# Row-gather buffering in the three attention layers: buffer and semaphore rotation across Pool, ScalarE and TensorE

A Trainium2 kernel in raw Bass, reviewed for correctness before it was run.

## The reference

~~~python
import numpy as np
import jax
import jax.numpy as jnp
def _softmax(x, axis=-1):
    return jax.nn.softmax(x, axis=axis)
def _gelu(x):
    return jax.nn.gelu(x, approximate=True)
def _silu(x):
    return jax.nn.silu(x)
def _sigmoid(x):
    return jax.nn.sigmoid(x)
def _layernorm(x, axis=-1, eps=1e-05):
    m = jnp.mean(x, axis=axis, keepdims=True)
    v = jnp.var(x, axis=axis, keepdims=True)
    return (x - m) / jnp.sqrt(v + eps)
def _scatter_add(tgt, idx, src, axis=0):
    return tgt.at[idx].add(src)
def _segment_sum(src, seg, n):
    return jax.ops.segment_sum(src, seg, n)
kernel_name = 'mk_gnn_resnorm_d4_gnn_r32_88ebed'
def setup_inputs(seed: int=0):
    np.random.seed(seed)
    _w = jnp.asarray
    def _rec_inputs():
        import jax
        import jax.numpy as jnp
        _gk = jax.random.key(seed)
        x = -0.0005121 + 1.001 * jax.random.normal(jax.random.fold_in(_gk, 1), (3125, 32), jnp.float32)
        src = jax.random.randint(jax.random.fold_in(_gk, 2), (100000,), 0, 3125, jnp.int32)
        dst = jax.random.randint(jax.random.fold_in(_gk, 3), (100000,), 0, 3125, jnp.int32)
        _o = jnp.argsort(dst, stable=True)
        src = src[_o]
        dst = dst[_o]
        edge_attr_4 = 0.000398945 + 1.00003 * jax.random.normal(jax.random.fold_in(_gk, 12), (100000, 4), jnp.float32)
        return (x, src, dst, edge_attr_4)
    x, src, dst, edge_attr_4 = _rec_inputs()
    def _L0_gnn_setup():
        import jax, jax.numpy as jnp
        import numpy as np
        N_NODES = 3125
        N_EDGES = 50000
        IN_DIM = 32
        HID = 64
        OUT_DIM = 32
        EDGE_DIM = 4
        key = jax.random.key(seed)
        ks = jax.random.split(key, 12)
        x = jax.random.normal(ks[0], (N_NODES, IN_DIM), dtype=jnp.float32)
        edge_index = jax.random.randint(ks[1], (2, N_EDGES), 0, N_NODES, dtype=jnp.int32)
        edge_attr = jax.random.normal(ks[2], (N_EDGES, EDGE_DIM), dtype=jnp.float32)
        def lin(k, fan_in, fan_out):
            kw, kb = jax.random.split(k)
            bound = 1.0 / np.sqrt(fan_in)
            W = jax.random.uniform(kw, (fan_in, fan_out), minval=-bound, maxval=bound, dtype=jnp.float32)
            b = jax.random.uniform(kb, (fan_out,), minval=-bound, maxval=bound, dtype=jnp.float32)
            return (W, b)
        W1, b1 = lin(ks[3], 2 * IN_DIM, HID)
        W2, b2 = lin(ks[4], HID, 2 * HID)
        W3, b3 = lin(ks[5], 2 * HID, HID)
        W4, b4 = lin(ks[6], HID, OUT_DIM)
        return {'x': x, 'edge_index': edge_index, 'edge_attr': edge_attr, 'W1': W1, 'b1': b1, 'W2': W2, 'b2': b2, 'W3': W3, 'b3': b3, 'W4': W4, 'b4': b4}
    _L0_gnn_all = _L0_gnn_setup()
    _L0_gnn_in = {k: v for k, v in _L0_gnn_all.items() if k in ('W1', 'b1', 'W2', 'b2', 'W3', 'b3', 'W4', 'b4')}
    del _L0_gnn_all
    def _L1_gnn_setup():
        import jax, jax.numpy as jnp
        import numpy as np
        NUM_NODES = 3125
        EMB_DIM = 32
        NUM_EDGES = 50000
        key = jax.random.key(seed)
        k1, k2 = jax.random.split(key)
        edge_index = jax.random.randint(k1, (2, NUM_EDGES), 0, NUM_NODES, dtype=jnp.int64)
        embedding_weight = jax.random.normal(k2, (NUM_NODES, EMB_DIM), dtype=jnp.float32)
        return {'edge_index': edge_index, 'embedding_weight': embedding_weight}
    _L1_gnn_all = _L1_gnn_setup()
    _L1_gnn_in = {k: v for k, v in _L1_gnn_all.items() if k in ()}
    del _L1_gnn_all
    def _L2_gnn_setup():
        import jax, jax.numpy as jnp
        import numpy as np
        N_NODES = 3125
        key = jax.random.key(seed)
        k1, k2, k3, k4 = jax.random.split(key, 4)
        features = jax.random.normal(k1, (N_NODES, 32), dtype=jnp.float32)
        src = jax.random.randint(k2, (50000,), 0, N_NODES, dtype=jnp.int64)
        dst = jax.random.randint(k3, (50000,), 0, N_NODES, dtype=jnp.int64)
        weight = jax.random.normal(k4, (32, 32), dtype=jnp.float32) * (1.0 / np.sqrt(32.0))
        bias = jnp.zeros((32,), dtype=jnp.float32)
        return {'features': features, 'src': src, 'dst': dst, 'weight': weight, 'bias': bias}
    _L2_gnn_all = _L2_gnn_setup()
    _L2_gnn_in = {k: v for k, v in _L2_gnn_all.items() if k in ('weight', 'bias')}
    del _L2_gnn_all
    def _L3_gnn_setup():
        import jax, jax.numpy as jnp
        import numpy as np
        N_NODES = 3125
        N_EDGES = 50000
        HEADS = 8
        CH = 32
        def _gatv2(x, src, dst, Wl, Wr, att, bias):
            H, C = att.shape
            xl = (x @ Wl).reshape(-1, H, C)
            xr = (x @ Wr).reshape(-1, H, C)
            e = jax.nn.leaky_relu(xl[src] + xr[dst], 0.2)
            logits = jnp.einsum('ehc,hc->eh', e, att)
            m = jax.ops.segment_max(logits, dst, num_segments=N_NODES)
            p = jnp.exp(logits - m[dst])
            denom = jax.ops.segment_sum(p, dst, num_segments=N_NODES)
            alpha = p / denom[dst]
            out = jax.ops.segment_sum(alpha[:, :, None] * xl[src], dst, num_segments=N_NODES)
            return out.mean(axis=1) + bias
        def _bn(x, gamma, beta):
            mu = x.mean(axis=0)
            var = jnp.mean((x - mu) ** 2, axis=0)
            return (x - mu) * jax.lax.rsqrt(var + 1e-05) * gamma + beta
        key = jax.random.key(seed)
        ks = jax.random.split(key, 32)
        d = {'patch_embs': jax.random.normal(ks[0], (N_NODES, CH), dtype=jnp.float32), 'edge_index': jax.random.randint(ks[1], (2, N_EDGES), 0, N_NODES, dtype=jnp.int64 if jax.config.read('jax_enable_x64') else jnp.int32), 'edge_attr': jax.random.normal(ks[2], (N_EDGES, 4), dtype=jnp.float32)}
        s = 1.0 / np.sqrt(CH)
        for i, k0 in zip((1, 2, 3), (3, 10, 17)):
            d[f'Wl{i}'] = jax.random.normal(ks[k0 + 0], (CH, HEADS * CH), dtype=jnp.float32) * s
            d[f'Wr{i}'] = jax.random.normal(ks[k0 + 1], (CH, HEADS * CH), dtype=jnp.float32) * s
            d[f'att{i}'] = jax.random.normal(ks[k0 + 2], (HEADS, CH), dtype=jnp.float32) * s
            d[f'b{i}'] = jnp.zeros((CH,), dtype=jnp.float32)
            d[f'g{i}'] = jnp.ones((CH,), dtype=jnp.float32)
            d[f'be{i}'] = jnp.zeros((CH,), dtype=jnp.float32)
        return d
    _L3_gnn_all = _L3_gnn_setup()
    _L3_gnn_in = {k: v for k, v in _L3_gnn_all.items() if k in ('Wl1', 'Wr1', 'att1', 'b1', 'g1', 'be1', 'Wl2', 'Wr2', 'att2', 'b2', 'g2', 'be2', 'Wl3', 'Wr3', 'att3', 'b3', 'g3', 'be3')}
    del _L3_gnn_all
    return {'x': x, 'src': src, 'dst': dst, 'edge_attr_4': edge_attr_4, 'L0_gnn_W1': _L0_gnn_in['W1'], 'L0_gnn_b1': _L0_gnn_in['b1'], 'L0_gnn_W2': _L0_gnn_in['W2'], 'L0_gnn_b2': _L0_gnn_in['b2'], 'L0_gnn_W3': _L0_gnn_in['W3'], 'L0_gnn_b3': _L0_gnn_in['b3'], 'L0_gnn_W4': _L0_gnn_in['W4'], 'L0_gnn_b4': _L0_gnn_in['b4'], 'L2_gnn_weight': _L2_gnn_in['weight'], 'L2_gnn_bias': _L2_gnn_in['bias'], 'L3_gnn_Wl1': _L3_gnn_in['Wl1'], 'L3_gnn_Wr1': _L3_gnn_in['Wr1'], 'L3_gnn_att1': _L3_gnn_in['att1'], 'L3_gnn_b1': _L3_gnn_in['b1'], 'L3_gnn_g1': _L3_gnn_in['g1'], 'L3_gnn_be1': _L3_gnn_in['be1'], 'L3_gnn_Wl2': _L3_gnn_in['Wl2'], 'L3_gnn_Wr2': _L3_gnn_in['Wr2'], 'L3_gnn_att2': _L3_gnn_in['att2'], 'L3_gnn_b2': _L3_gnn_in['b2'], 'L3_gnn_g2': _L3_gnn_in['g2'], 'L3_gnn_be2': _L3_gnn_in['be2'], 'L3_gnn_Wl3': _L3_gnn_in['Wl3'], 'L3_gnn_Wr3': _L3_gnn_in['Wr3'], 'L3_gnn_att3': _L3_gnn_in['att3'], 'L3_gnn_b3': _L3_gnn_in['b3'], 'L3_gnn_g3': _L3_gnn_in['g3'], 'L3_gnn_be3': _L3_gnn_in['be3']}
def reference(x, src, dst, edge_attr_4, L0_gnn_W1, L0_gnn_b1, L0_gnn_W2, L0_gnn_b2, L0_gnn_W3, L0_gnn_b3, L0_gnn_W4, L0_gnn_b4, L2_gnn_weight, L2_gnn_bias, L3_gnn_Wl1, L3_gnn_Wr1, L3_gnn_att1, L3_gnn_b1, L3_gnn_g1, L3_gnn_be1, L3_gnn_Wl2, L3_gnn_Wr2, L3_gnn_att2, L3_gnn_b2, L3_gnn_g2, L3_gnn_be2, L3_gnn_Wl3, L3_gnn_Wr3, L3_gnn_att3, L3_gnn_b3, L3_gnn_g3, L3_gnn_be3):
    import jax
    import jax.numpy as jnp
    def _L0_gnn_ref(x, edge_index, edge_attr, W1, b1, W2, b2, W3, b3, W4, b4):
        import jax, jax.numpy as jnp
        import numpy as np
        N_NODES = 3125
        N_EDGES = 50000
        IN_DIM = 32
        HID = 64
        OUT_DIM = 32
        EDGE_DIM = 4
        j_idx = edge_index[0]
        i_idx = edge_index[1]
        x_j = x[j_idx]
        x_i = x[i_idx]
        msg = jnp.concatenate([x_i, x_j - x_i], axis=-1)
        h = jax.nn.relu(msg @ W1 + b1)
        h = jax.nn.relu(h @ W2 + b2)
        h = jax.nn.relu(h @ W3 + b3)
        m = h @ W4 + b4
        s = jax.ops.segment_sum(m, i_idx, num_segments=N_NODES)
        cnt = jax.ops.segment_sum(jnp.ones((m.shape[0],), m.dtype), i_idx, num_segments=N_NODES)
        return s / jnp.maximum(cnt, 1.0)[:, None]
    def _L1_gnn_ref(edge_index, embedding_weight):
        import jax, jax.numpy as jnp
        import numpy as np
        NUM_NODES = 3125
        EMB_DIM = 32
        NUM_EDGES = 50000
        row, col = (edge_index[0], edge_index[1])
        n = embedding_weight.shape[0]
        ones = jnp.ones(row.shape[0], dtype=embedding_weight.dtype)
        deg = jax.ops.segment_sum(ones, col, num_segments=n)
        deg_inv_sqrt = jnp.where(deg > 0, jax.lax.rsqrt(jnp.maximum(deg, 1.0)), 0.0)
        norm = deg_inv_sqrt[row] * deg_inv_sqrt[col]
        msgs = embedding_weight[row] * norm[:, None]
        out = jax.ops.segment_sum(msgs, col, num_segments=n)
        return out
    def _L2_gnn_ref(features, src, dst, weight, bias):
        import jax, jax.numpy as jnp
        import numpy as np
        N_NODES = 3125
        n = features.shape[0]
        ones = jnp.ones(src.shape[0], dtype=features.dtype)
        deg_out = jax.ops.segment_sum(ones, src, num_segments=n)
        deg_in = jax.ops.segment_sum(ones, dst, num_segments=n)
        norm_src = jax.lax.rsqrt(jnp.maximum(deg_out, 1.0))
        norm_dst = jax.lax.rsqrt(jnp.maximum(deg_in, 1.0))
        h = features * norm_src[:, None]
        msgs = h[src]
        agg = jax.ops.segment_sum(msgs, dst, num_segments=n)
        agg = agg * norm_dst[:, None]
        out = agg @ weight + bias
        return jax.nn.relu(out)
    def _L3_gnn_ref(patch_embs, edge_index, edge_attr, Wl1, Wr1, att1, b1, g1, be1, Wl2, Wr2, att2, b2, g2, be2, Wl3, Wr3, att3, b3, g3, be3):
        import jax, jax.numpy as jnp
        import numpy as np
        N_NODES = 3125
        N_EDGES = 50000
        HEADS = 8
        CH = 32
        def _gatv2(x, src, dst, Wl, Wr, att, bias):
            H, C = att.shape
            xl = (x @ Wl).reshape(-1, H, C)
            xr = (x @ Wr).reshape(-1, H, C)
            e = jax.nn.leaky_relu(xl[src] + xr[dst], 0.2)
            logits = jnp.einsum('ehc,hc->eh', e, att)
            m = jax.ops.segment_max(logits, dst, num_segments=N_NODES)
            p = jnp.exp(logits - m[dst])
            denom = jax.ops.segment_sum(p, dst, num_segments=N_NODES)
            alpha = p / denom[dst]
            out = jax.ops.segment_sum(alpha[:, :, None] * xl[src], dst, num_segments=N_NODES)
            return out.mean(axis=1) + bias
        def _bn(x, gamma, beta):
            mu = x.mean(axis=0)
            var = jnp.mean((x - mu) ** 2, axis=0)
            return (x - mu) * jax.lax.rsqrt(var + 1e-05) * gamma + beta
        loop = jnp.arange(N_NODES, dtype=edge_index.dtype)
        src = jnp.concatenate([edge_index[0], loop])
        dst = jnp.concatenate([edge_index[1], loop])
        x = patch_embs
        x = _bn(jax.nn.leaky_relu(_gatv2(x, src, dst, Wl1, Wr1, att1, b1), 0.01) + x, g1, be1)
        x = _bn(jax.nn.leaky_relu(_gatv2(x, src, dst, Wl2, Wr2, att2, b2), 0.01) + x, g2, be2)
        x = _bn(_gatv2(x, src, dst, Wl3, Wr3, att3, b3) + x, g3, be3)
        return x
    edge_index = jnp.stack([src, dst])
    x = _layernorm(x + _L0_gnn_ref(x, edge_index, edge_attr_4, L0_gnn_W1, L0_gnn_b1, L0_gnn_W2, L0_gnn_b2, L0_gnn_W3, L0_gnn_b3, L0_gnn_W4, L0_gnn_b4), axis=-1)
    x = _layernorm(x + _L1_gnn_ref(edge_index, x), axis=-1)
    x = _layernorm(x + _L2_gnn_ref(x, src, dst, L2_gnn_weight, L2_gnn_bias), axis=-1)
    x = _layernorm(x + _L3_gnn_ref(x, edge_index, edge_attr_4, L3_gnn_Wl1, L3_gnn_Wr1, L3_gnn_att1, L3_gnn_b1, L3_gnn_g1, L3_gnn_be1, L3_gnn_Wl2, L3_gnn_Wr2, L3_gnn_att2, L3_gnn_b2, L3_gnn_g2, L3_gnn_be2, L3_gnn_Wl3, L3_gnn_Wr3, L3_gnn_att3, L3_gnn_b3, L3_gnn_g3, L3_gnn_be3), axis=-1)
    return x
_drawn_inputs = setup_inputs
def setup_inputs(seed=0):
    import zlib
    import numpy as np
    out = dict(_drawn_inputs(seed))
    spreads = {'L2_gnn_bias': (0.0, 0.1),
     'L3_gnn_b1': (0.0, 0.504),
     'L3_gnn_g1': (1.0, 0.6),
     'L3_gnn_be1': (0.0, 0.8),
     'L3_gnn_b2': (0.0, 0.518),
     'L3_gnn_g2': (1.0, 0.6),
     'L3_gnn_be2': (0.0, 0.8),
     'L3_gnn_b3': (0.0, 0.8),
     'L3_gnn_g3': (1.0, 0.2),
     'L3_gnn_be3': (0.0, 0.1)}
    factors = {'L0_gnn_W1': 2.904,
     'L0_gnn_b1': 8.0,
     'L0_gnn_b2': 4.197,
     'L3_gnn_Wr1': 5.673,
     'L3_gnn_att1': 3.201,
     'L3_gnn_Wr2': 5.974,
     'L3_gnn_att2': 2.978,
     'L3_gnn_Wr3': 3.621}
    for name, (base, spread) in spreads.items():
        noise = np.random.default_rng([zlib.crc32(name.encode()), seed]).standard_normal(out[name].shape)
        drawn = base * np.exp(spread * noise) if base else spread * noise
        out[name] = jnp.asarray(drawn.astype(out[name].dtype))
    for name, factor in factors.items():
        out[name] = (out[name] * factor).astype(out[name].dtype)
    return out
~~~

## The kernel before

This version passed the check below.

Parts that the change does not touch are left out, as marked.

~~~python
from contextlib import ExitStack
import numpy as np
import concourse.bass as bass
from concourse import mybir
ALU = mybir.AluOpType
ACT = mybir.ActivationFunctionType
AX = mybir.AxisListType
F32 = mybir.dt.float32
BF16 = mybir.dt.bfloat16
I32 = mybir.dt.int32
F16 = mybir.dt.float16
P = 128
N = 3125
C = 32
E = 100000
W = -(-N // P)
LAST = N - (W - 1) * P
BLOCK = 256
BLOCKS = -(-E // BLOCK)
STEPS = -(-(BLOCKS + W - 1) // 8) * 8
SLOTS = 2 * STEPS
G = SLOTS // 8
HALF = G // 2
ROWS = 4
NO_NODE = 8191
HID = 64
H = 8
HC = H * C
LAYERS = 3
PIECES = 16
PIECE = 4
CHUNK = PIECES * PIECE
CHUNKS = SLOTS // CHUNK
Q = SLOTS // PIECES
LAG = 10
TAIL = G - 8
SPAN = 512
HALF_W = 13
FOLD = SPAN // P
GROUPS = -(-W // FOLD)
DENSE = [g for g in range(G) if 6 * g % 13 >= 7]
PLAIN = [g for g in range(G) if 6 * g % 13 < 7]
LEAD = 24
ND, NP, NS = len(DENSE), len(PLAIN), 4 * len(DENSE)
ITEMS = [x for i in range(NS) for x in [("dense", i)] + [("plain", p) for p in range(NP * i // NS, NP * (i + 1) // NS)]]
BIG = 1e30
EPS = 1e-5
TAB = C + 3 * C // 2
ZC = HC + H
HK = C + 1
PC = H * HK
NT = -(-(W * P) // 512)
YT = -(-2 * W // 4)
QUADS = -(-W // 4)
TURNS = [x for i in range(2) for x in [("row", 2 * i, 0), ("window", i, 0), ("row", 2 * i, 1), ("row", 2 * i, 2), ("window", i, 1),
                                       ("row", 2 * i + 1, 0), ("row", 2 * i + 1, 1), ("window", i, 2), ("row", 2 * i + 1, 2)]]
SMALL_COPIES = [[(P, 0, 512), (P, 512, 512), (P, 1024, 512), (HID, 1536, P)], [(P, 0, 512), (P, 512, 2 * P), (C, 768, P)]]
assert G % 4 == 0 and SLOTS % CHUNK == 0 and Q % 4 == 0 and G == 8 * CHUNKS
def build(nc, x, edge_blocks, L0, W_gcn, b_gcn, gat, out):
    with ExitStack() as ctx:
        def sb(name, shape, dt=F32):
            return ctx.enter_context(nc.sbuf_tensor(name, shape, dt))
        def sem(name):
            return ctx.enter_context(nc.semaphore(name))
        ps = ctx.enter_context(nc.psum_tensor("ps", [P, 8, 512], F32))
        table = nc.dram_tensor("table", [W * P, TAB], F32).ap()
        turned_dram = nc.dram_tensor("turned_dram", [G, P, 8 * P], BF16).ap()
        d_dram = nc.dram_tensor("d_dram", [STEPS, BLOCK], F16).ap()
        r_dram = nc.dram_tensor("r_dram", [STEPS, BLOCK], F16).ap()
        flag_dram = [nc.dram_tensor(f"flag_dram{k}", [STEPS, BLOCK], BF16).ap() for k in range(2)]
        hot_dram = nc.dram_tensor("hot_dram", [G, P, 8 * P], F32).ap()
        X = sb("X", [P, W, C])
        XQ = sb("XQ", [P, QUADS * P])
# ... lines 74 to 76 left out
        acc = sb("acc", [P, W, 272])
        idx = sb("idx", [P, SLOTS], I32)
        dloc = sb("dloc", [P, SLOTS])
        region0 = sb("region0", [P, SLOTS * H])
# ... lines 81 to 85 left out
        packed = sb("packed", [1, G], I32)
        rows = sb("rows", [P, 3, 8, TAB])
        x0_dram = nc.dram_tensor("x0_dram", [P, W * C], F32).ap()
        hot = sb("hot", [P, 2, 8, P])
# ... lines 90 to 95 left out
        ident = sb("ident", [P, P])
        identb = sb("identb", [P, P], BF16)
        iota = sb("iota", [P, P])
        ones = sb("ones", [P, P])
# ... lines 100 to 187 left out
        bt = [o0[:, 1024 + 2048 * k:1024 + 2048 * (k + 1)].bitcast(BF16).rearrange("p (k e) -> p k e", k=FOLD)
              for k in range(2)]
        rows4 = [rows[:, 0, :, :], rows[:, 1, :, :]] + [o0[:, 5120 + 640 * k:5120 + 640 * (k + 1)].rearrange(
            "p (j c) -> p j c", j=8) for k in range(2)]
        parts4 = [r.rearrange("p j c -> p (j c)").bitcast(BF16).rearrange("p (j c) -> p j c", j=8) for r in rows4]
# ... lines 193 to 196 left out
        IOTA, DEG, GB, DB = 5, 7, 2, (4, 6)
# ... lines 198 to 206 left out
        hotb = o1[:, 2560:3584].bitcast(BF16).rearrange("p (b j n) -> p b j n", b=2, j=8)
        rowparts = [rows[:, b, :, :].rearrange("p j c -> p (j c)").bitcast(BF16).rearrange("p (j c) -> p j c", j=8)
                    for b in range(3)]
        px = [o1[:, k * 8 * 272:(k + 1) * 8 * 272].rearrange("p (j c) -> p j c", j=8) for k in range(2)]
        lg, upto, most_, weight = (o1[:, 4352 + 512 * k:4352 + 512 * (k + 1)] for k in range(4))
        lasts = o0[:, 0:512]
        rz = [r.rearrange("p (k c) -> p k c", k=4) for r in (o2[:, 0:2048], o0[:, 4608:6656])]
        xs = o2[:, 2048:2048 + 2 * CHUNK * HK].rearrange("p (a n j c) -> p a n j c", a=2, n=8, j=8)
        endmax = o0[:, 512:1024]
        ysum = o2[:, 0:W * HC].rearrange("p (w k) -> p w k", w=W)
        yself = o1[:, 0:W * HC].rearrange("p (w k) -> p w k", w=W)
        yT = o0
        YC = accf[:, 0:QUADS * P]
        YJ = accf[:, QUADS * P:2 * QUADS * P]
        XT, Z, LG, PB, AG, MISC = 0, 1, 3, 4, 5, 7
        def sum_bank(k, side, i):
            return Z + i if k >= TAIL and side == 1 else AG + i
        x_in, x_zeroed, zeros_made = sem("x_in"), sem("x_zeroed"), sem("zeros_made")
        exp_asked, exp_done = sem("exp_asked"), sem("exp_done")
# ... lines 226 to 243 left out
        gathered = [sem(f"gathered{b}") for b in range(3)]
        rows_in3 = [sem(f"rows_in3_{b}") for b in range(3)]
        x0_stored, x0_in = sem("x0_stored"), sem("x0_in")
        hot_made = sem("hot_made")
# ... lines 248 to 256 left out
        halves_in = [sem(f"halves_in{b}") for b in range(2)]
        x_made, xt_ready, xs_kept = sem("x_made"), sem("xt_ready"), sem("xs_kept")
        rz_made, l_summed, lg_copied = sem("rz_made"), sem("l_summed"), sem("lg_copied")
        heads_made, tails_turned = sem("heads_made"), sem("tails_turned")
# ... lines 261 to 268 left out
        xwin_in = [sem(f"xwin_in{b}") for b in range(2)]
        xT_copied = sem("xT_copied")
        h1_summed, h1_made = sem("h1_summed"), sem("h1_made")
        h2_summed, h2_made = sem("h2_summed"), sem("h2_made")
        h3_summed, h3_made = sem("h3_summed"), sem("h3_made")
        agg_summed = sem("agg_summed")
        acc_added = sem("acc_added")
        src_abs, src_hot, grp_hot = sem("src_abs"), sem("src_hot"), sem("grp_hot")
        degree_step, degree_summed = sem("degree_step"), sem("degree_summed")
        r_made, r_stored = sem("r_made"), sem("r_stored")
        r1_in = [sem(f"r1_in{b}") for b in range(2)]
        bt1_made, one_read, one_picked, one_kept = sem("bt1_made"), sem("one_read"), sem("one_picked"), sem("one_kept")
        tab_kept = sem("tab_kept")
        r_in = [sem(f"r_in{b}") for b in range(2)]
        dhot_in = [sem(f"dhot_in{b}") for b in range(2)]
        rows_in4 = [sem(f"rows_in{q}") for q in range(4)]
        bt_made, dense_read, picked_made = sem("bt_made"), sem("dense_read"), sem("picked_made")
        found_made = sem("found_made")
        dense_summed, dense_added = sem("dense_summed"), sem("dense_added")
        plain_hot, plain_summed, plain_added = sem("plain_hot"), sem("plain_summed"), sem("plain_added")
        z_summed = sem("z_summed")
        px_made = sem("px_made")
        root_asked, root_done = sem("root_asked"), sem("root_done")
        small_asked, small_turned, small_copied = sem("small_asked"), sem("small_turned"), sem("small_copied")
        small_summed = sem("small_summed")
        zn_summed, zn_read = sem("zn_summed"), sem("zn_read")
        y_asked, y_folded, y_turned, y_copied, y_summed = sem("y_asked"), sem("y_folded"), sem("y_turned"), sem("y_copied"), sem("y_summed")
        bn_asked, bn_summed = sem("bn_asked"), sem("bn_summed")
        xq_turned, xq_made, squared = sem("xq_turned"), sem("xq_made"), sem("squared")
        scaled, norm_turned, x_given, tab_copied = sem("scaled"), sem("norm_turned"), sem("x_given"), sem("tab_copied")
        h3_biased, linked = sem("h3_biased"), sem("linked")
        out_stored = sem("out_stored")
        block = ctx.enter_context(nc.Block())
        n_gat = {3 + l: l for l in range(LAYERS)}
        def piece_of(g):
            return 4 * (g % 2) + g % 8 // 2
        def piece_slots(g):
            c, n = g // 8, piece_of(g)
            return [CHUNK * c + PIECE * n + j for j in range(4)] + [CHUNK * c + CHUNK // 2 + PIECE * n + j for j in range(4)]
        def rows_there(l, g):
            n = l * G + g
            return rows_in3[n % 2], 16 * sum(8 - k % 2 for k in range(n % 2, n + 1, 2))
        def pool_edges(pool):
            pool.wait_ge(table_stored, 16)
            for g in range(G):
                if g >= 3:
                    pool.wait_ge(x0_made, 4 * (g - 2))
                for j in range(7):
                    pool.indirect_dma_start(
                        rows[:, g % 3, j, :], None, table,
                        bass.IndirectOffsetOnAxis(ap=idx[:, 8 * g + j:8 * g + j + 1], axis=0)).then_inc(gathered[g % 3], 16)
        def pool_attention(pool, l):
            pool.wait_ge(table_stored, 16 * (l + 4))
            for g in range(G):
                n = l * G + g
                if n >= 2:
                    pool.wait_ge(x_made, 4 * (n - 1))
                    pool.wait_ge(xs_kept, n - 1)
                for j, s in enumerate(piece_slots(g)[0:8 - g % 2]):
                    pool.indirect_dma_start(
                        rows[:, n % 2, j, :], None, table,
                        bass.IndirectOffsetOnAxis(ap=idx[:, s:s + 1], axis=0)).then_inc(rows_in3[n % 2], 16)
        def pool_convolution(pool, pas):
            if pas == 1:
                pool.wait_ge(small_turned, 1)
            else:
                pool.wait_ge(x_given, 2)
            pool.memset(acc[:, :, 0:3 * C], 0.0).then_inc(acc_zeroed, 1)
            pool.wait_ge(table_stored, 16 * (pas + 1))
            for p_, g in enumerate(PLAIN):
                at = (pas - 1) * NP + p_
                if at >= 4:
                    pool.wait_ge(plain_summed, at - 3)
                for j in range(8):
                    read = (8 * p_ + j - LEAD) * NS // (8 * NP)
                    if read > 0:
                        pool.wait_ge(dense_read, (pas - 1) * NS + read)
                    pool.indirect_dma_start(
                        rows4[at % 4][:, j, :], None, table,
                        bass.IndirectOffsetOnAxis(ap=idx[:, 8 * g + j:8 * g + j + 1], axis=0)).then_inc(rows_in4[at % 4], 16)
        @block.gpsimd
        def _(pool):
            pool.iota(iota[:, :], [[1, P]], 0, 0, allow_small_or_imprecise_dtypes=True).then_inc(consts_made, 1)
            pool.memset(ones[:, :], 1.0).then_inc(consts_made, 1)
            pool.wait_ge(consts_made, 2)
            pool.affine_select(ident[:, :], ones[:, :], [[-1, P]], ALU.is_equal, 0.0, 0, 1).then_inc(consts_made, 1)
            pool.iota(step4, [[P, 4]], 0, 1, allow_small_or_imprecise_dtypes=True
                      ).then_inc(consts_made, 1)
            pool.iota(lastmask[:, :], [[0, 1]], 0, 1, allow_small_or_imprecise_dtypes=True).then_inc(consts_made, 1)
            pool.iota(lane[:, :], [[0, 1]], 0, 1, allow_small_or_imprecise_dtypes=True).then_inc(consts_made, 1)
            pool.wait_ge(steps_made, 1)
            for g in range(4):
                pool.indirect_dma_start(
                    blocks_i[:, g, :], None, edge_blocks,
                    bass.IndirectOffsetOnAxis(ap=block_no[:, g:g + 1], axis=0)).then_inc(blocks_in, 16)
            pool.wait_ge(idx_made, 1)
            pool_edges(pool)
            pool_convolution(pool, 1)
            pool_convolution(pool, 2)
            for l in range(LAYERS):
                pool_attention(pool, l)
        def window_of(eng, code, k):
            return nc.s_assert_within(eng.snap((code >> (5 * k)) & 31), 0, W - 1,
                                      skip_runtime_bounds_check_because="DVE clamps the windows that it packs")
        def load_windows(sp, codes, at, b):
            code = sp.value_load(codes[0:1, at], min_val=0, max_val=(1 << 20) - 1)
            for k in range(4):
                w = window_of(sp, code, k)
                sp.dma_start(xwin[:, b, k, :], table[bass.ds(w * P, P), C:TAB].bitcast(BF16)
                             ).then_inc(xwin_in[b], 16)
        def sp_pass0(sp):
            sp.wait_ge(table_stored, 16)
            sp.wait_ge(r_stored, 128)
            def numbers_for(g):
                if g >= G:
                    return
                b = g % 2
                if g >= 2:
# ... lines 387 to 389 left out
            def sources_for(c):
                if c >= CHUNKS:
                    return
                if c >= 2:
                    sp.wait_ge(bt0_made, FOLD * (c - 1))
# ... lines 395 to 398 left out
            def windows_for(g):
                if g >= G:
                    return
                if g >= 2:
                    sp.wait_ge(x0_made, 4 * (g - 1))
# ... lines 404 to 424 left out
        def sp_attention(sp, l):
            sp.wait_ge(table_stored, 16 * (l + 4))
            def rows_for(g):
                b, c, n = g % 2, g // 8, piece_of(g)
                if l * G + g >= 2:
                    sp.wait_ge(x_made, 4 * (l * G + g - 1))
                load_windows(sp, packed2, slice(g, g + 1), b)
                for half in range(2):
# ... lines 433 to 443 left out
            def numbers_for(c):
                if c >= CHUNKS:
                    return
                at = l * CHUNKS + c
                if at >= 2:
# ... lines 449 to 464 left out
        def stationary_there(d):
            return (bt_made, FOLD * (d + 1)) if d < ND else (bt2_made, FOLD * (d - ND + 1))
        def numbers_of(sp, pas, d):
            at, g = (pas - 1) * ND + d, DENSE[d]
# ... lines 469 to 484 left out
        def store_table(sp, n):
            sp.wait_ge(table_ready, n + 1)
            sp.wait_ge(tab_copied, n)
            sp.dma_start(table.rearrange("(w p) c -> p w c", p=P), tab[:, :, :]).then_inc(table_stored, 16)
        weights = [
            (w1[0:C, 0:HID], L0[0][C:2 * C, :]), (w1[2 * C:3 * C, HID:P], L0[0][C:2 * C, :]),
# ... lines 491 to 545 left out
            sp_convolution(sp, 1)
            for d in range(2):
                numbers_of(sp, 2, d)
            store_table(sp, 2)
            sp_convolution(sp, 2)
            for l in range(LAYERS):
                store_table(sp, 3 + l)
                if l == 0:
                    sp.dma_start(x0_dram, X[:, :, :].rearrange("p w c -> p (w c)")).then_inc(x0_stored, 16)
                sp_attention(sp, l)
            sp.wait_ge(x0_stored, 16)
            sp.wait_ge(bt1_made, FOLD * CHUNKS * LAYERS)
            sp.dma_start(T2[:, :, :].rearrange("p w c -> p (w c)"), x0_dram).then_inc(x0_in, 16)
            sp.wait_ge(table_ready, 4 + LAYERS)
            sp.dma_start(out[0:(W - 1) * P, :].rearrange("(w p) c -> p w c", p=P), X[:, 0:W - 1, :]).then_inc(out_stored, 16)
            sp.dma_start(out[(W - 1) * P:N, :], X[0:LAST, W - 1, :]).then_inc(out_stored, 16)
            sp.wait_ge(out_stored, 32)
        def act_pass0(act):
            def flags_for(r):
                if r == 0:
                    act.wait_ge(flags_stored, 128)
                for to, of in ((newF, flag_dram[0]), (newR, flag_dram[1])):
                    lines = of.rearrange("a (f e) -> (a f) e", f=2).rearrange("(c r q) e -> r c (q e)", c=CHUNKS, r=PIECES)
                    act.dma_start(to[H * r:H * r + H, :, :].rearrange("p (c q) e -> p c (q e)", c=CHUNKS),
                                  lines[r].partition_broadcast(H)).then_inc(flags_in, 16)
            for s in range(G + 1):
                if 4 <= s < 4 + PIECES:
                    flags_for(s - 4)
                if s > 0:
                    act.wait_ge(h1_summed, s)
                    act.activation(h1, ps[:, 4, :], ACT.Relu, bias=bcol[:, 0:1]).then_inc(h1_made, 1)
                    act.wait_ge(h2_summed, s)
                    act.activation(h2, ps[:, 5:7, :].rearrange("p k c -> p (k c)"), ACT.Relu, bias=bcol[:, 1:2]
                                   ).then_inc(h2_made, 1)
                if s < G:
                    act.wait_ge(x0_made, 4 * (s + 1))
                    act.activation(xT[:, s % 2, :], ps[:, 0, :], ACT.Copy).then_inc(xT_copied, 1)
        def act_attention(act, l):
            def keep(g):
                act.wait_ge(*rows_there(l, g))
                n = 8 - g % 2
                act.activation(xs[:, (g // 8) % 2, g % 8, 0:n, 0:C], rows[:, (l * G + g) % 2, 0:n, 0:C], ACT.Copy).then_inc(xs_kept, 1)
            def turn(g):
                act.wait_ge(x_made, 4 * (l * G + g + 1))
                act.activation(xT[:, g % 2, :], ps[:, XT, :], ACT.Copy).then_inc(xt_ready, 1)
            def leaky(g, t):
                act.wait_ge(z_summed, 4 * (l * G + g) + 2 * t + 2)
                if g >= 2:
                    act.wait_ge(l_summed, 4 * (l * G + 2 * (g // 2)))
                for side in range(2):
                    act.activation(rz[g % 2][:, 2 * t + side, :], ps[:, Z + side, :], ACT.Relu).then_inc(rz_made, 1)
            def weights_of(k):
                n = piece_of(k)
                if k >= 2:
                    act.wait_ge(att_summed, 4 * (l * G + k - 1))
                to = px[k % 2].rearrange("p (a j) c -> p a j c", a=2)
                act.activation(to[:, :, :, PC:PC + H],
                               endmax.rearrange("p (j a r) -> p a j r", j=4, a=2)[:, :, :, H * n:H * n + H],
                               ACT.Copy).then_inc(pm_made, 1)
            keep(0)
            turn(0)
            for u in range(G + LAG):
                phase, done = u % 8, u // 8 - 1
                if phase == 0 and 0 <= done < CHUNKS:
                    act.wait_ge(l_summed, 4 * (l * G + 8 * done + 8))
                    act.activation(lg, ps[:, LG, :], ACT.Copy).then_inc(lg_copied, 1)
                if phase == 2 and 0 <= done < CHUNKS:
                    act.wait_ge(lasts_turned, l * CHUNKS + done + 1)
                    act.activation(endmax, ps[:, MISC, :], ACT.Copy).then_inc(endmax_copied, 1)
                    act.wait_ge(endmax_copied, l * CHUNKS + done + 1)
                    weights_of(8 * done)
                if u < G:
                    leaky(u, 0)
                k = u + 1 - LAG
                if 0 <= k < G and k % 8 != 0:
                    weights_of(k)
                if u < G:
                    leaky(u, 1)
                if phase == 1 and 0 <= done < CHUNKS:
                    act.wait_ge(d_made, l * CHUNKS + done + 1)
                    act.activation(weight, weight, ACT.Exp).then_inc(weight_made, 1)
                    act.wait_ge(e_made, l * CHUNKS + done + 1)
                    act.activation(fall[:, :], fall[:, :], ACT.Exp).then_inc(fall_made, 1)
# ... lines 629 to 650 left out
        def act_small(act, n):
            act.wait_ge(small_turned, n + 1)
            for rows_, k, c in SMALL_COPIES[n]:
                act.activation(nodeT[0:rows_, k:k + c], ps[0:rows_, k // 512, k % 512:k % 512 + c], ACT.Copy
                               ).then_inc(small_copied, 1)
        def act_table(act, n):
            act.wait_ge(x_given, n)
            act.activation(tab[:, :, 0:C], (T1[:, :, :] if n < 3 else X[:, :, :]), ACT.Copy).then_inc(tab_copied, 1)
        def act_root(act, n):
            act.wait_ge(root_asked, n + 1)
            act.activation(root[:, 0:powers[n].shape[1]], powers[n], ACT.Sqrt).then_inc(root_done, 1)
        @block.scalar
        def _(act):
# ... lines 664 to 691 left out
            for to, of in ((XQ[:, 0:512], ps[:, 2, :]), (XQ[:, 512:768], ps[:, 3, 0:256]), (XQ[0:C, 768:896], ps[0:C, 3, 256:384])):
                act.activation(to, of, ACT.Copy).then_inc(xq_made, 1)
            for l in range(LAYERS):
                if l > 0:
# ... lines 696 to 699 left out
                for n in range(YT):
                    c = min(4, 2 * W - 4 * n) * P
                    act.wait_ge(y_turned, l * YT + n + 1)
                    act.activation(yT[:, 512 * n:512 * n + c], ps[:, 1 + n % 6, 0:c], ACT.Copy).then_inc(y_copied, 1)
                act.wait_ge(scaled, 2 * l + 1)
                for k, (p_, a, b) in enumerate(((P, 0, 768), (C, 768, 768 + LAST))):
# ... lines 706 to 713 left out
        def pe_pass0(pe):
# ... lines 715 to 725 left out
            def rows_in(g):
# ... lines 727 to 732 left out
                for kind, j, s in TURNS:
                    for side in range(2):
# ... lines 735 to 739 left out
                        elif 4 * side + j < 7:
                            mm = pe.matmul(ps[q:q + C, 0, j * P:(j + 1) * P],
                                           rowparts[g % 3][:, 4 * side + j, 2 * C + s * C:2 * C + (s + 1) * C],
                                           identb[:, :], start=(s == 0), stop=(s == 2))
                        elif s == 0:
                            pe.matmul(ps[q:q + C, 0, j * P:(j + 1) * P], one0[:, g % 4, :], ident[:, :], start=True, stop=True
# ... lines 746 to 835 left out
                mm.then_inc(degree_step, 1)
            pe.wait_ge(table_ready, pas + 1)
            if pas == 1:
                pe.wait_ge(zeros_made, 1)
                pe.wait_ge(grp_hot, 1)
                pe.matmul(ps[:, DEG, 0:W], zeros[:, 0:P], zeros[:, 0:W], start=True, stop=False, skip_group_check=True)
            counted = 0
            for n, (kind, i) in enumerate(ITEMS):
                if kind == "dense":
                    read(i)
                    if i > 0:
                        sum_dense(i - 1)
                else:
                    sum_plain(i)
                while pas == 1 and counted < G and counted * len(ITEMS) < (n + 1) * G:
                    degree(counted)
                    counted += 1
            sum_dense(NS - 1)
            if pas == 1:
                pe.matmul(ps[:, DEG, 0:W], zeros[:, 0:P], zeros[:, 0:W], start=False, stop=True,
                          skip_group_check=True).then_inc(degree_summed, 1)
        def pe_attention(pe, l):
            def rows_in(g):
                b = g % 2
                pe.wait_ge(xt_ready, l * G + g)
                pe.wait_ge(halves_in[b], 32 * (l * HALF + g // 2 + 1))
                pe.wait_ge(xwin_in[b], 64 * ((l + 1) * HALF + g // 2 + 1))
                pe.wait_ge(*rows_there(l, g))
                if g % 2 == 1:
                    pe.wait_ge(one_kept, (l * G + g) // 2 + 1)
                for kind, j, s in TURNS:
                    for side in range(2):
                        q, at = 64 * side, 4 * side + j
                        if kind == "window":
                            mm = pe.matmul(ps[q + C:q + 2 * C, XT, 2 * j * P:2 * (j + 1) * P],
                                           xwin[:, b, 2 * side + j, s * C:(s + 1) * C],
                                           turned[:, b, (4 * side + 2 * j) * P:(4 * side + 2 * j + 2) * P], start=(s == 0), stop=(s == 2))
                            if j == 1 and s == 2:
                                mm.then_inc(x_made, 1)
                        elif at < 7 or g % 2 == 0:
                            mm = pe.matmul(ps[q:q + C, XT, j * P:(j + 1) * P],
                                           rowparts[(l * G + g) % 2][:, at, 2 * C + s * C:2 * C + (s + 1) * C], identb[:, :],
                                           start=(s == 0), stop=(s == 2))
                            if j == 3 and s == 2:
                                mm.then_inc(x_made, 1)
                        elif s == 0:
                            pe.matmul(ps[q:q + C, XT, j * P:(j + 1) * P], xs[:, (g // 8) % 2, g % 8, 7, 0:C],
                                      ident[:, :], start=True, stop=True).then_inc(x_made, 1)
            def z_half(g, t):
                pe.wait_ge(xt_ready, l * G + g + 1)
                pe.wait_ge(rz_made, 4 * (l * G + g) + 2 * t)
                for side in range(2):
                    q = 64 * side
                    pe.matmul(ps[:, Z + side, :], wcat[l][q:q + 64, side, t * P:(t + 1) * P], xT[q:q + 64, g % 2, :],
                              start=True, stop=True).then_inc(z_summed, 1)
            def linear(pair):
                m = pair[0] % 8 // 2
                if m == 0:
                    pe.wait_ge(lg_copied, l * CHUNKS + pair[0] // 8)
                for g in pair:
                    for side in range(2):
                        q, at = 64 * side, 64 * side + 32 * (g % 2)
                        pe.matmul(ps[at:at + 32, LG, :], linblk[l][q:q + 64, (3 - m) * H:(7 - m) * H],
                                  xT[q:q + 64, g % 2, :], start=(m == 0), stop=False, skip_group_check=True)
            def logits(pair):
                m = pair[0] % 8 // 2
                pe.wait_ge(rz_made, 4 * (l * G + pair[1]) + 4)
                for t in range(2):
                    for g in pair:
                        for side in range(2):
                            at = 64 * side + 32 * (g % 2)
                            pe.matmul(ps[at:at + 32, LG, :], attblk[l][:, t, (3 - m) * H:(7 - m) * H],
                                      rz[g % 2][:, 2 * t + side, :], start=False, stop=(m == 3 and t == 1),
                                      skip_group_check=True).then_inc(l_summed, 1)
            def read_one(g):
                c, m = g // 8, g % 8 // 2
                at = l * CHUNKS + c
                pe.wait_ge(bt1_made, FOLD * (at + 1))
                if l * G + g > 1:
                    pe.wait_ge(one_picked, (l * G + g) // 2)
                for k in range(FOLD):
                    cols = len(range(k, W, FOLD)) * C
                    for s in range(3):
# ... lines 919 to 1026 left out
        def quad(i, q):
            return ps[q * C:(q + 1) * C, 7 if i < 4 else 0, (i % 4) * P:(i % 4 + 1) * P]
        def pe_attention_out(pe, l):
            def project(i):
# ... lines 1031 to 1069 left out
        def _(pe):
# ... lines 1071 to 1096 left out
            for l in range(LAYERS):
                pe_attention(pe, l)
                pe_attention_out(pe, l)
        def wide(ap, cols):
            return ap.unsqueeze(2).broadcast_to([ap.shape[0], ap.shape[1], cols])
        def down(ap, k):
            return ap.unsqueeze(1).broadcast_to([ap.shape[0], k, ap.shape[1]])
        @block.vector
        def _(v):
# ... lines 1106 to 1151 left out
            def out_parts(k):
                return [(slice(0, W - 1), ps[:, 8 - k:8, 0:W // k * C].rearrange("p q (i c) -> p i q c", c=C)),
                        (slice(W - 1, W), ps[:, 8 - k:9 - k, W // k * C:(W // k + 1) * C].rearrange("p q (i c) -> p i q c", c=C))]
            for t in [w1[:, :], w2[:, :, :]] + [w[:, :, :] for w in wcat] + [w[:, :, :] for w in attblk] + [w[:, :] for w in linblk]:
# ... lines 1156 to 1208 left out
            for k in range(FOLD):
                ts(lanes[:, k:k + 1], lane[:, 0:1], float(P * k), None, ALU.add)
            cp(identb[:, :], ident[:, :])
            ts(step_tmp, step_win, float(W - 1), None, ALU.min)
            quad = step_tmp[0:1, 0:STEPS].rearrange("p (g k) -> p g k", k=4)
# ... lines 1214 to 1228 left out
            for r, to in enumerate((src, dstf)):
# ... lines 1230 to 1235 left out
                if r == 0:
                    cp(idx[:, :], src)
                    v.sem_inc(idx_made, 1)
            for k, to in enumerate((newF, newR)):
# ... lines 1240 to 1313 left out
            def add0(g):
# ... lines 1315 to 1317 left out
                for k, w in enumerate(windows):
                    at = acc[:, bass.ds(w, 1), 0:HID + 1].rearrange("p a c -> p (a c)")
                    if g + k > 0:
                        v.wait_ge(acc_added, 4 * g + k)
# ... lines 1322 to 1420 left out
            def gcn(pas):
                base, dbase = (pas - 1) * NP, (pas - 1) * ND
                order = [(acc_zeroed, pas)]
                def found(g, cols):
                    code = v.value_load(packed[0:1, g:g + 1], min_val=0, max_val=(1 << 20) - 1)
                    places = [acc[:, bass.ds(window_of(v, code, k), 1), 0:cols] for k in range(4)]
                    for place in places:
                        v.lower_ap(place)
                    return [place.rearrange("p a c -> p (a c)") for place in places]
                def add(at, of, made, count):
                    v.wait_ge(*order[0])
                    v.tensor_tensor(at, at, of, ALU.add).then_inc(made, 1)
                    order[0] = (made, count)
                def stationary(d, k):
                    if d >= dbase + ND:
                        return
                    b = d % 2
                    if k == 0:
# ... lines 1439 to 1463 left out
                def plain_one_hot(p_):
                    if p_ >= NP:
                        return
                    at, g = base + p_, PLAIN[p_]
                    v.tensor_tensor(hotb[:, at % 2, :, :], wide(dloc[:, 8 * g:8 * g + 8], P), down(ps[:, IOTA, 0:P], 8),
# ... lines 1469 to 1487 left out
                def run():
# ... lines 1489 to 1505 left out
                    link(v.tensor_reduce(summed, acc[:, :, 0:3 * C].rearrange("p w (k c) -> p w c k", k=3), AX.X, ALU.add))
                return begin, run
            begin, run = gcn(1)
            begin()
# ... lines 1510 to 1550 left out
            def pick_one(l, g):
# ... lines 1552 to 1557 left out
                v.wait_ge(one_picked, at + 1)
                v.tensor_reduce(xs[:, (g // 8) % 2, g % 8, 7, 0:C], cand.rearrange("p g c -> p c g"), AX.X, ALU.add
                                ).then_inc(one_kept, 1)
            def attention(l):
                def found(k):
                    code = v.value_load(packed2[0:1, k:k + 1], min_val=0, max_val=(1 << 20) - 1)
                    return [window_of(v, code, i) for i in range(4)]
                def weigh(k, side):
                    n = piece_of(k)
                    if k % 8 == 0:
                        v.wait_ge(weight_turned, l * CHUNKS + k // 8 + 1)
                    v.wait_ge(xs_kept, l * G + k + 1)
                    if k % 2 == 1:
                        v.wait_ge(one_kept, (l * G + k) // 2 + 1)
                    to = px[k % 2][:, 4 * side:4 * side + 4, 0:PC].rearrange("p j (h k) -> p j h k", k=HK)
                    at = ps[:, PB, :].rearrange("p (j a r) -> p a j r", j=4, a=2)[:, side, :, H * n:H * n + H]
                    v.tensor_tensor(to, at.unsqueeze(3).broadcast_to([P, 4, H, HK]),
                                    xs[:, (k // 8) % 2, k % 8, 4 * side:4 * side + 4, :].unsqueeze(2).broadcast_to([P, 4, H, HK]),
                                    ALU.mult).then_inc(px_made, 1)
                def weigh_two(k, side, i):
                    n, j = piece_of(k), 4 * side + 2 * i
                    if i == 0:
                        v.wait_ge(xs_kept, l * G + k + 1)
                        if k % 2 == 1:
                            v.wait_ge(one_kept, (l * G + k) // 2 + 1)
                    to = px[k % 2][:, j:j + 2, 0:PC].rearrange("p j (h k) -> p j h k", k=HK)
                    at = ps[:, PB, :].rearrange("p (j a r) -> p a j r", j=4, a=2)[:, side, 2 * i:2 * i + 2, H * n:H * n + H]
                    made = v.tensor_tensor(to, at.unsqueeze(3).broadcast_to([P, 2, H, HK]),
                                           xs[:, (k // 8) % 2, k % 8, j:j + 2, :].unsqueeze(2).broadcast_to([P, 2, H, HK]),
                                           ALU.mult)
                    if i == 1:
                        made.then_inc(px_made, 1)
                def add_one(k, side, i, windows):
                    m = 4 * (l * G + k) + 2 * side + i
                    at = acc[:, bass.ds(windows[2 * side + i], 1), 0:PC + H].rearrange("p a c -> p (a c)")
                    v.wait_ge(att_summed, m + 1)
                    v.wait_ge(att_added, m)
# ... lines 1595 to 1598 left out
                def scan_ahead(c, first):
                    return v.tensor_tensor_scan(upto, newF[:, 4 * c:4 * c + 4, :].rearrange("p q e -> p (q e)"), lg, first,
                                                ALU.add, ALU.max)
                def scan_back(c, first):
                    return v.tensor_tensor_scan(most_[:, ::-1],
                                                newR[:, 4 * c:4 * c + 4, :].rearrange("p q e -> p (q e)")[:, ::-1],
                                                upto[:, ::-1], first, ALU.add, ALU.max)
# ... lines 1606 to 1636 left out
                for u in range(8, G + LAG):
# ... lines 1638 to 1645 left out
                    if phase == 2 and ends and c > 0:
                        at = acc[:, bass.ds(windows[0], 1), 0:PC].rearrange("p a (h k) -> p (a h) k", k=HK)
                        v.wait_ge(att_added, 4 * (l * G + k))
                        link(v.tensor_tensor(at, at, fscale[:, :].unsqueeze(2).broadcast_to([P, H, HK]), ALU.mult))
# ... lines 1650 to 1698 left out
            for l in range(LAYERS):
# ... lines 1700 to 1720 left out
                link(v.memset(acc[:, :, :], 0.0))
                link(v.memset(xs[:, :, :, :, C:HK], 1.0))
                attention(l)
                v.wait_ge(att_added, 4 * G * (l + 1))
# ... lines 1725 to 1789 left out
def kernel(**inputs):
# ... lines 1791 to 1796 left out
    def given(name, a):
        a = _np.ascontiguousarray(a)
        arrays[f"in_{name}"] = a
        return nc.dram_tensor(f"in_{name}", a.shape, _mybir.dt.from_np(a.dtype), kind="ExternalInput").ap()
    src, dst = _np.asarray(inputs["src"]), _np.asarray(inputs["dst"])
    pad = BLOCKS * BLOCK - E
    none = _np.full(pad + 1, NO_NODE, dst.dtype)
    rows = [_np.concatenate([src, _np.zeros(pad, src.dtype)]), _np.concatenate([dst, none[1:]]),
            _np.concatenate([none[:1], dst, none[1:]])[:-1], _np.concatenate([dst[1:], none])]
    blocks = _np.stack([r.reshape(BLOCKS, BLOCK) for r in rows], axis=1).reshape(BLOCKS, ROWS * BLOCK)
    x = given("x", inputs["x"])
    edge_blocks = given("edge_blocks", blocks)
# ... lines 1809 to 1812 left out
    out = nc.dram_tensor("out_0", (N, C), _mybir.dt.from_np(_np.dtype("float32")), kind="ExternalOutput").ap()
    build(nc, x, edge_blocks, L0, W_gcn, b_gcn, gat, out)
    r = _run(nc, [arrays], core_ids=[0])
    return r.results[0]["out_0"]
~~~

## The change

The attention layers gather table rows into `rows`, which has three slots, but rotate through only two of them. The change rotates through all three, so Pool may issue the gathers of group n while groups n-1 and n-2 are still being consumed. The slot index, the semaphore in `rows_in3`, the cumulative count in `rows_there` and Pool's two release waits all move from a period of two to a period of three.

~~~diff
--- before.py
+++ after.py
@@ -306,9 +306,9 @@
             c, n = g // 8, piece_of(g)
             return [CHUNK * c + PIECE * n + j for j in range(4)] + [CHUNK * c + CHUNK // 2 + PIECE * n + j for j in range(4)]
         def rows_there(l, g):
             n = l * G + g
-            return rows_in3[n % 2], 16 * sum(8 - k % 2 for k in range(n % 2, n + 1, 2))
+            return rows_in3[n % 3], 16 * sum(8 - k % 2 for k in range(n % 3, n + 1, 3))
         def pool_edges(pool):
             pool.wait_ge(table_stored, 16)
             for g in range(G):
                 if g >= 3:
@@ -320,15 +320,15 @@
         def pool_attention(pool, l):
             pool.wait_ge(table_stored, 16 * (l + 4))
             for g in range(G):
                 n = l * G + g
-                if n >= 2:
-                    pool.wait_ge(x_made, 4 * (n - 1))
-                    pool.wait_ge(xs_kept, n - 1)
+                if n >= 3:
+                    pool.wait_ge(x_made, 4 * (n - 2))
+                    pool.wait_ge(xs_kept, n - 2)
                 for j, s in enumerate(piece_slots(g)[0:8 - g % 2]):
                     pool.indirect_dma_start(
-                        rows[:, n % 2, j, :], None, table,
-                        bass.IndirectOffsetOnAxis(ap=idx[:, s:s + 1], axis=0)).then_inc(rows_in3[n % 2], 16)
+                        rows[:, n % 3, j, :], None, table,
+                        bass.IndirectOffsetOnAxis(ap=idx[:, s:s + 1], axis=0)).then_inc(rows_in3[n % 3], 16)
         def pool_convolution(pool, pas):
             if pas == 1:
                 pool.wait_ge(small_turned, 1)
             else:
@@ -583,9 +583,9 @@
         def act_attention(act, l):
             def keep(g):
                 act.wait_ge(*rows_there(l, g))
                 n = 8 - g % 2
-                act.activation(xs[:, (g // 8) % 2, g % 8, 0:n, 0:C], rows[:, (l * G + g) % 2, 0:n, 0:C], ACT.Copy).then_inc(xs_kept, 1)
+                act.activation(xs[:, (g // 8) % 2, g % 8, 0:n, 0:C], rows[:, (l * G + g) % 3, 0:n, 0:C], ACT.Copy).then_inc(xs_kept, 1)
             def turn(g):
                 act.wait_ge(x_made, 4 * (l * G + g + 1))
                 act.activation(xT[:, g % 2, :], ps[:, XT, :], ACT.Copy).then_inc(xt_ready, 1)
             def leaky(g, t):
@@ -873,9 +873,9 @@
                             if j == 1 and s == 2:
                                 mm.then_inc(x_made, 1)
                         elif at < 7 or g % 2 == 0:
                             mm = pe.matmul(ps[q:q + C, XT, j * P:(j + 1) * P],
-                                           rowparts[(l * G + g) % 2][:, at, 2 * C + s * C:2 * C + (s + 1) * C], identb[:, :],
+                                           rowparts[(l * G + g) % 3][:, at, 2 * C + s * C:2 * C + (s + 1) * C], identb[:, :],
                                            start=(s == 0), stop=(s == 2))
                             if j == 3 and s == 2:
                                 mm.then_inc(x_made, 1)
                         elif s == 0:
~~~

## The check

The check is the build for the chip, then a run in the instruction-level simulator with its race detector on. The run must end, and the outputs must be finite and agree with the reference within bounds. The ways it can end:

A. it passes
B. a data race: two accesses to the same memory (SBUF, PSUM or DRAM) that nothing orders, a PSUM bank conflict among them
C. a semaphore race: a wait that different increments can meet, or an increment or clear that is not ordered with a wait and can change what the wait sees
D. deadlock or hang: instructions wait on each other for ever, whether the build finds the cycle, the simulator stops, or the run times out
E. NaN or inf turns up in an output or on the way
F. wrong values: finite, but they differ from the reference by more than the check allows
G. a read of memory that was never written or still holds another tile's data, or an access out of bounds
H. the build refuses the kernel: no space, an operand or instruction that the hardware rules do not allow, or a check of the builder such as low-precision accumulation
I. the chip stops the program with an error

## The review, before the run

**Sizes.** E = 100000 gives BLOCKS = 391, STEPS = 416, SLOTS = 832, G = 104 and CHUNKS = 13. `rows` is `[P, 3, 8, TAB]`, `rows_in3` is built with `range(3)`, and `rowparts` has three views. Index 2 therefore exists everywhere it is now used.

**Slot agreement.** Pool writes `rows[:, n % 3, j, :]` with n = l*G + g. ScalarE reads `rows[:, (l * G + g) % 3, ...]` and TensorE reads `rowparts[(l * G + g) % 3]`. Since 104 % 3 = 2, layers 1 and 2 do not start on slot 0. All three engines use the running n, so they still agree.

**Counts.** A group issues 8 - g % 2 gathers of 16 each. G is even, so n % 2 equals g % 2 in every layer.
- Groups 0, 3, 6 on semaphore 0 add 128, 112, 128.
- `rows_there` gives 128, 240, 368 for them, and for group 104 it starts at 104 % 3 = 2, which is correct.

Each wait asks for the full sum. The Trainium skill's "DMA: Bandwidth & Descriptors" says that only the full count proves the data has landed.

**Semaphore shared by n and n+3.** Gathers of n+3 start after `x_made >= 4*(n+1)` and `xs_kept >= n+1`. Both TensorE and ScalarE passed their wait for n before raising those, so later increments cannot satisfy the wait for n.

**Release of a slot.** For n >= 3, Pool waits for `4 * (n - 2)` on `x_made` and `n - 2` on `xs_kept`, which is completion of group n-3.
- Even groups raise `x_made` twice at the windows and twice at row 3.
- Odd groups raise it twice at the windows, once at row 3 of side 0 and once at the `xs` transpose.
- Both make 4, from one in-order engine. Matmuls that read slots 4 to 6 precede the group's last increment.
- `keep` raises `xs_kept` once per group.

**First use of slot 2.** Group n = 2 of layer 0 has no release wait. Earlier visible traffic on slot 2 is `pool_edges` and the TensorE reads in `pe_pass0`. The convolutions use slots 0 and 1 plus parts of `o0` through `rows4`. `table_stored >= 64` needs the fourth table store, which waits for `table_ready` after both convolutions. Slots 0 and 1 are covered the same way.

**Layer boundary.** Pool waits for `16 * (l + 4)` before any gather of the next layer. TensorE has consumed every gather of layer l before that layer's output exists, so no gather can overlap the table rewrite.

**Indirect pacing.** Faster gathers let `keep(g)` become ready sooner. It overwrites `xs` of group g-16. ScalarE's program order also holds `weights_of(k)` with k = u + 1 - 10, which waits for `att_summed` of group k-2. That bounds its lead to about a dozen groups, inside the two-chunk `xs` buffer. `xwin`, `turned` and `xT` keep their own two-slot waits.

**Deadlock.** Pool's waits only become weaker, and TensorE and ScalarE still wait for gathers already issued without needing later ones.

**Outstanding gathers.** At most 24 gathers are in flight. Pass 0 already allows 21 and the convolutions 32.

**Uninitialised reads.** Odd groups leave slot 7 unwritten. `keep` reads `0:n` with n = 7, and TensorE takes that row from `xs`. A slot now alternates parity, but an even group always gathers all eight rows.

**Numerics.** The values and the order of sums are unchanged.

**Least trust.** The unseen view definitions deserve the least trust: a scratch tile placed in `rows[:, 2]` during attention would now collide with a gather. The visible aliases of `rows` are only `rows4`, `parts4` and `rowparts`. The attention scratch that is shown lies in `o0`, `o1`, `o2` and `acc`, so this looks unlikely.

Chances: A 88%, B 6%, C 1%, D 1%, E 0.5%, F 2%, G 0.5%, H 0.5%, I 0.5%.

Forecast: A

## The result

The version passed the check. It also gave the right result on a Trainium2 chip.

## Which parts matter

Each of these was run through the same check:

- the change without its part at lines 310 to 310 (from `return rows_in3[n % 2], 16 * sum(8 - k % 2 for k in range(n % 2, n + 1`) of the kernel before: deadlocked ("DeadlockException: Deadlock detected! / simulate(): machine quiescent with 44 timeline(s) still parked — deadlock: /   core 0 I-123599: parked on SemWait { wait: SyncWait { sync_type: semaphore, id: 234, ant_name: Some("zn_summed"), wait_mode: sem_ge_imm, wait_value: Some(9), wait_reg: None }, receive_overhead_ns: 7 }")
- the change without its part at lines 324 to 330 (from `if n >= 2:`) of the kernel before: deadlocked ("DeadlockException: Deadlock detected! / simulate(): machine quiescent with 44 timeline(s) still parked — deadlock: /   core 0 I-123601: parked on SemWait { wait: SyncWait { sync_type: semaphore, id: 234, ant_name: Some("zn_summed"), wait_mode: sem_ge_imm, wait_value: Some(9), wait_reg: None }, receive_overhead_ns: 7 }")
- the change without its part at lines 587 to 587 (from `act.activation(xs[:, (g // 8) % 2, g % 8, 0:n, 0:C], rows[:, (l * G + `) of the kernel before: failed with a data race ("RaceCondition: Single-core race (core 0) / READ(rows) without proper synchronization with prior op WRITE(rows) that updates rows_in3_0 to 144, but this READ only waited on rows_in3_0 >= 128. The prior op is SDMA packets on SWDGE queue 0 (qPoolDynamic) engines 0,1,2,3,4,5,6,7,8,9,10,11,12,13,14,15 (#1651 on engine 0). / Prior Instruction I-6077 :  PL DMACopy out=[dt.float32@rows_set:[[1920, 128], [1, 80]]] in=[dt.float32@table_set:[[80, 3200], [1, 80]], dt.int32@idx_set+20:[[832, 128], [1, 1]], R[Pool_last_index_6075]] queue=qPoolDynamic mode=Copy oob_is_")

## Why

**The index and the counter move together.** Besides Pool's release waits, the period appears in four changed places: the Pool destination `rows[:, n % 3, j, :]` with its semaphore `rows_in3[n % 3]`, the wait built by `rows_there`, the ScalarE read in `keep`, and the TensorE read `rowparts[(l * G + g) % 3]`. All four use the running number n = l * G + g. G is 104 and 104 % 3 is 2, so layer 1 begins on slot 2 for every engine alike. A slip to `g % 3` on one side would part writer and reader from layer 1 on; not run.

**The count.** A semaphore used to carry groups of one parity; now it carries both in turn. `16 * sum(8 - k % 2 for k in range(n % 3, n + 1, 3))` adds 128 or 112 per group and follows that. k % 2 matches g % 2 because G is even.

With the old `rows_there` left in, group 2 asks for `rows_in3[0]` at 256. Group 0 gives 128 and group 3 gives 112, so the value is 240. In Pool's order, group 5's wait comes before group 6's gathers, the next to raise semaphore 0. That wait wants `x_made` at 12. In TensorE's order the wait of group 2 comes before its four `x_made` increments, so `x_made` stands at 8. TensorE waits for group 6's gathers, and Pool waits before them for TensorE's group 2. That run deadlocked. The printed wait on `zn_summed` at 9 is one of 44 parked, and its line is not shown; the circle is counted from the code.

**Producer against consumers.** With the Pool part left out, Pool raises only `rows_in3[0]` and `rows_in3[1]`. The consumers' wait for group 2 is on `rows_in3[2]` at 128, which nothing raises. In Pool's order group 4 waits for `x_made` at 12 after groups 2 and 3 have been issued; TensorE would raise it only after its group 2 wait. That run also deadlocked.

**The slot that is read.** With `keep` left on `% 2`, its group 2 reads slot 0 while Pool has put group 2 in slot 2. The race message names a write that takes `rows_in3_0` to 144, which is 128 from group 0 plus the first gather of group 3. The operand `idx_set+20` agrees: `piece_of(3)` is 5, and 4 * 5 is column 20. On that semaphore the reader had only waited for 128, which ScalarE did in `keep(0)`; `keep(2)` waits on `rows_in3[2]` instead, so the message fits its read.

**Release of a slot.** Before writing group n, from n = 3 on, Pool waits for `4 * (n - 2)` on `x_made` and `n - 2` on `xs_kept`. Those values mean that group n-3, the last user of the slot, has been read by TensorE and ScalarE. The same waits keep group n+3's increments from meeting the wait for group n. One step looser, `4 * (n - 3)`, would let Pool write a slot that TensorE may still be reading; not run.

**First use of slot 2.** Group 2 of layer 0 has no release wait. `table_stored` at 64 covers it, since the fourth store follows both convolutions.

**Not settled.** Leaving out only the TensorE part was not run; it should race as `keep` did. Nothing shown isolates the release distance. The later calls of `keep` and several loop bodies are left out, so the spacing in `xs` rests on the passing run and not on lines that can be read.

## On a chip

The version gave the right result on a Trainium2 chip, but no run count or timing spread is shown, so other timings of the gathers stay open. "DMA: Bandwidth & Descriptors" in the Trainium skill warns that when DMAs in flight share a semaphore, a later one's increments can satisfy an earlier wait. By the code this is closed here: each wait asks for the whole group's sum, and group n+3 is issued only after group n was read.

## The review in hindsight

The forecast was right. The deciding step was to check that index, semaphore and count all use the running n, and then to show under "Semaphore shared by n and n+3" that both consumers pass their wait for n before Pool may issue n+3. The left-out runs bear out the first half: each broke agreement between the parts and failed.

Two points are looser than they look. "At most 24 gathers are in flight" is a safe bound, but three consecutive groups hold 8 + 7 + 8 or 7 + 8 + 7, so at most 23. The paragraph on indirect pacing gives a lead of "about a dozen groups" for `keep`, yet only the call `keep(0)` is visible. The place of the later calls in ScalarE's loop, on which that number depends, cannot be read from the printed lines. The passing run supports the conclusion, not the number.

## What to carry to other kernels

When a buffer's rotation period changes, list every place where the period appears: the write index, each reader's index, the semaphore chosen, the cumulative count and the release distance. Work the first trips by number, past the first reuse of a slot under the new period: in the two deadlocks and the race above the trouble began at group 2, the first that the old and new periods place differently. When amounts differ from trip to trip, recompute the sum per semaphore, since the new period may mix trips that the old one kept apart.
